# A change to a kernel

A Trainium2 kernel in raw Bass. Each change is traced through the code before it is run; then its result is given, and at the end why.

## The inputs

The reference program's inputs, by name, type and shape:

~~~text
x: float32 [3125, 256]
src: int32 [50000]
dst: int32 [50000]
edge_weight1: float32 [50000, 1]
L0_gnn_mW1: float32 [513, 256]
L0_gnn_mb1: float32 [256]
L0_gnn_ln_g: float32 [256]
L0_gnn_ln_b: float32 [256]
L0_gnn_mW2: float32 [256, 256]
L0_gnn_mb2: float32 [256]
L0_gnn_uW1: float32 [512, 256]
L0_gnn_ub1: float32 [256]
L0_gnn_uW2: float32 [256, 256]
L0_gnn_ub2: float32 [256]
L0_mix_Wqkv: float32 [1536, 256]
L0_mix_Wout: float32 [256, 512]
L0_mix_bout: float32 [256]
L0_ffn_gamma: float32 [256]
L0_ffn_beta: float32 [256]
L0_ffn_Wr: float32 [256, 8]
L0_ffn_br: float32 [8]
L0_ffn_W1: float32 [8, 256, 512]
L0_ffn_b1: float32 [8, 512]
L0_ffn_W2: float32 [8, 512, 256]
L0_ffn_b2: float32 [8, 256]
~~~

## The kernel

This version passes the check below. Parts that the changes do not touch are left out, as marked.

~~~python
import concourse.bass as bass
from concourse import mybir
from contextlib import ExitStack
F32 = mybir.dt.float32
F32R = mybir.dt.float32r
F16 = mybir.dt.float16
I32 = mybir.dt.int32
U32 = mybir.dt.uint32
U16 = mybir.dt.uint16
ALU = mybir.AluOpType
ACT = mybir.ActivationFunctionType
AX = mybir.AxisListType
EPS = 1e-5
ROUND = 12582912.0
RSQRT_MAGIC = 1597463007
class Steps:
    def __init__(self, engine, semaphore):
        self.engine, self.semaphore, self.count, self.turns = engine, semaphore, 0, None
    def did(self, instruction):
        instruction.then_inc(self.semaphore, 1)
        self.count += 1
    def join(self):
        self.engine.wait_ge(self.semaphore, self.count if self.turns is None else self.turns + self.count)
# ... lines 24 to 28 left out
def gps_layer(nc, x, src, dst, edge_weight1, mW1, mb1, ln_g, ln_b, mW2, mb2, uW1, ub1, uW2, ub2,
# ... lines 30 to 32 left out
    NP = 125
    NB = N // NP
    EC = E // NP
    KD = D // 128
    G = 2
# ... lines 38 to 46 left out
    UNITS = ((E + NB * GROUPS * (CHUNK - 1)) // CHUNK + NB * (UNIT_CHUNKS - 1)) // UNIT_CHUNKS
# ... lines 48 to 55 left out
    NE, _, HID = W1.shape
    HC = HID // 128
    TOPK = 2
    SLOT_TILES = (TOPK * N + NE * 127) // 128
    KT = TOPK * NB
# ... lines 61 to 68 left out
    with ctx:
        def sem(name):
            return ctx.enter_context(nc.semaphore(name))
# ... lines 72 to 76 left out
        def at(name, shape, dt, owner, byte=0):
            return nc.alloc_sbuf_tensor_at(name, shape, dt, offset=place[owner] + byte)
# ... lines 79 to 83 left out
        def inside(name, shape, dt, owner):
            t = at(name, shape, dt, owner, filled[owner])
            filled[owner] += nbytes(shape, dt)
            assert filled[owner] <= size_of[owner], (owner, name, filled[owner])
            return t
        NODE = NB * D * 4
# ... lines 90 to 100 left out
        res = at("res_t", [128, NB, D], F32, "res")
# ... lines 102 to 139 left out
        assert 2 * NODE >= 2 * GC * 4 * (128 + 4 * PLACES) + GC * 4 * PLACES
# ... lines 141 to 143 left out
        lane_e, place_e, dst_e, row_e = (at(n, [128, EC], F32, "work", 1600 * i)
                                         for i, n in enumerate(("lane_e_t", "place_e_t", "dst_e_t", "row_e_t")))
        w_hi_e, w_lo_e = (at(n, [128, EC], F32R, "work", 1600 * (4 + i)) for i, n in enumerate(("w_hi_e_t", "w_lo_e_t")))
        sort_sb = at("sort_sb_t", [128, GROUPS, RUNS, CHUNK, 4], F32, "edges")
        table_in = at("table_in_t", [128, LOADS, 512], F32, "work", 20480)
        bias_bc = at("bias_bc_t", [128, D], F32, "work", 32768)
        bout_bc = at("bout_bc_t", [128, D], F32, "work", 33792)
        wkv_nat = at("wkv_nat_t", [128, 2 * QC, D], F32, "work", 20480)
        wout_nat = at("wout_nat_t", [128, KD, NQ], F32, "work", 28672)
        dst_stage = [at(f"dst_stage{i}", [128, D], F32, "work", 1024 * i) for i in range(2)]
        kv_sq = at("kv_sq_t", [128, 2 * NQ], F32, "work", 2048)
        k_n = [at(f"k_n{i}", [128, NQ], F32, "work", 6144 + 2048 * i) for i in range(2)]
        v_n = [at(f"v_n{i}", [128, NQ], F32, "work", 10240 + 2048 * i) for i in range(2)]
        msg1 = at("msg1_t", [128, TURN, G, D], F32, "work")
        hotT = at("hotT_t", [128, 2, UE], F32R, "work", 20480)
        msg1n = at("msg1n_t", [128, 2, G, D], F32, "work", 22528)
        SPLIT = (KD * G - 1) * 128
        msg1T_hi = at("msg1T_hi_t", [128, 2, SPLIT], F32R, "work", 26624)
        msg1T_f = at("msg1T_f_t", [128, 2, 128], F32, "work", 29696)
        msg1T_lo = at("msg1T_lo_t", [128, 2, SPLIT], F32R, "weights")
        msg2 = at("msg2_t", [128, 2, G, D], F32, "work", 30720)
        aggT = [at(f"aggT{i}", [128, KD, 4, NP], F32, "work", 4096 * i) for i in range(2)]
        hidT = [at(f"hidT{i}", [128, KD, 4, NP], F32, "work", 8192 + 4096 * i) for i in range(2)]
        xm = at("xm_t", [128, NB, D], F32, "work")
        x2T = [at(f"x2T{i}", [128, KD, NP], F32, "work", NODE + 1024 * i) for i in range(2)]
        assert 8192 + 4096 * 2 <= NODE
        w1_sb = at("w1_sb_t", [128, NE, KD, HID], F32, "src_hi")
        b1_bc = at("b1_bc_t", [128, NE, HID], F32, "src_hi", 32768)
        w2_sb = at("w2_sb_t", [128, NE, HC, D], F32, "blocks")
        w2_rest = at("w2_rest_t", [128, NE, HC, D], F32R, "blocks")
        w2_lead = at("w2_lead_t", [128, NE, HC, D], F32R, "weights")
        b2_bc = at("b2_bc_t", [128, NE, D], F32, "blocks", 32768)
        slot_x = [at(f"slot_x{i}", [128, D], F32, "work", 1024 * i) for i in range(4)]
        slot_xT = [at(f"slot_xT{i}", [128, KD, 128], F32, "work", 4096 + 1024 * i) for i in range(2)]
        slot_h = [at(f"slot_h{i}", [128, HID], F32, "work", 6144 + 2048 * i) for i in range(2)]
        slot_hT = [at(f"slot_hT{i}", [128, HC, 128], F32R, "work", 10240 + 2048 * i) for i in range(2)]
        slot_hR = [at(f"slot_hR{i}", [128, HC, 128], F32R, "work", 24576 + 2048 * i) for i in range(2)]
        slot_y = [at(f"slot_y{i}", [128, D], F32, "work", 14336 + 1024 * i) for i in range(2)]
        slot_z = [at(f"slot_z{i}", [128, D], F32, "work", 16384 + 1024 * i) for i in range(2)]
        sum_a = at("sum_a_t", [128, N * D // 128], F32, "res")
        sum_b = at("sum_b_t", [128, N * D // 128], F32, "work")
        BATCH = 5
        tile_hot = at("tile_hot", [128, 2, BATCH, SLOT_TILES], F32, "work", NODE + 4480)
        tile_val = at("tile_val", [128, 2, BATCH, 2, SLOT_TILES], F32, "work", NODE)
        w = lambda n, s, t=F32: inside(n, s, t, "weights")
# ... lines 189 to 191 left out
        hot = at("hot_t", [128, TURN, G, 128], F32R, "weights", filled["weights"])
        wkvT = w("wkvT", [128, KD, 2 * NQ])
        wq_nat = w("wq_nat", [128, QC, D])
        ident_r = at("ident_r", [128, 128], F32R, "weights", filled["weights"] - 2048)
        w2_hi = at("w2_hi_t", [128, KD, D], F32R, "weights", filled["weights"])
# ... lines 197 to 207 left out
        earlier = s("earlier", [128, 128])
        ones = s("ones", [128, 128])
# ... lines 210 to 219 left out
        logit0 = s("logit0", [128, NE])
        eps2_col = s("eps2_col", [128, 1])
# ... lines 222 to 224 left out
        meanvar = s("meanvar", [128, NB, 2])
        rstd = s("rstd", [128, NB])
# ... lines 227 to 230 left out
        wmean = at("wmean", [128, KD * 2 * HEADS], F32, "work", 15360)
        lb_bc = at("lb_bc_t", [128, KD, 128], F32, "work", 17408)
        shift = at("shift_t", [128, D], F32, "work", 18432)
        beta_bc = at("beta_bc_t", [128, KD, 128], F32, "work", 14336)
# ... lines 235 to 240 left out
        nw_t = s("nw_t", [128, 2, G])
        place["w2c_raw"], size_of["w2c_raw"], filled["w2c_raw"] = place["weights"] + 4096, 2048, 0
        e = lambda n, sh, t=F32: inside(n, sh, t, "w2c_raw")
        est = e("est", [128, TURN, G, 6])
        emv = e("emv", [128, TURN, G, 2])
        nw_y = e("nw_y", [128, TURN, G])
        nw_b = e("nw_b", [128, TURN, G])
        nw_v = e("nw_v", [128, 2, G])
        nw_s = e("nw_s", [128, 2, G])
# ... lines 250 to 257 stand in the diff
        top_e = at("top_e", [128, NB, 8], U32, "edges", 6400)
        top_f = inside("top_f", [128, TOPK, NB], F32, "late")
        slot_i = inside("slot_i", [128, TOPK, NB], I32, "late")
# ... lines 261 to 267 stand in the diff
        e_til = inside("e_til", [128, NE], F32, "late")
        e_end = inside("e_end", [128, NE], F32, "late")
        e_le = at("e_le", [1, SLOT_TILES, NE], F32, "edges", 0)
        tile_f = inside("tile_f", [1, SLOT_TILES], F32, "late")
        tile_e = inside("tile_e", [1, SLOT_TILES], I32, "late")
        lane_hot = inside("lane_hot", [128, 2, BATCH, 128], F32, "late")
        slot_q = inside("slot_q", [128, 2, KT], I32, "late")
        lane_f = inside("lane_f", [128, KT], F32, "late")
        slot_t = inside("slot_t", [128, KT], F32, "late")
        from_row = inside("from_row", [128, SLOT_TILES], I32, "late")
        to_row = inside("to_row", [128, SLOT_TILES], I32, "late")
        no_token = inside("no_token", [128, SLOT_TILES], F32, "late")
        gate = inside("gate", [128, SLOT_TILES + 2], F32, "late")
        gate_now = inside("gate_now", [128, 4], F32, "late")
        ps = ctx.enter_context(nc.psum_tensor("ps", [128, 8, 512], F32))
        def bank(b, n=512, rows=128, first=0):
            return ps[0:rows, b, first:first + n]
        edges_in, x_in, mw1_in, bw_in = sem("edges_in"), sem("x_in"), sem("mw1_in"), sem("bw_in")
        wmix_in, small_in, upd_w_in, uw1_in = sem("wmix_in"), sem("small_in"), sem("upd_w_in"), sem("uw1_in")
        zeros_out, recs_in = sem("zeros_out"), sem("recs_in")
        consts, fills, sort_consts = sem("consts"), sem("fills"), sem("sort_consts")
        dve_step, act_step, pool_step = sem("dve_step"), sem("act_step"), sem("pool_step")
        wT_ps, wT_sb = sem("wT_ps"), sem("wT_sb")
        src_in, onehot_ok, place_ps, placed, prep_ps, prep_ok = (sem(n) for n in (
# ... lines 292 to 294 left out
        reached_ok, sort_in, sort_ps, sort_ok, chunk_ps, chunk_ok = (sem(n) for n in (
            "reached_ok", "sort_in", "sort_ps", "sort_ok", "chunk_ps", "chunk_ok"))
        scattered, table_ps = sem("scattered"), sem("table_ps")
        table_sb = sem("table_sb")
        var_ok, sd_ok, xn_ok, xnT_ps, xnT_sb = sem("var_ok"), sem("sd_ok"), sem("xn_ok"), sem("xnT_ps"), sem("xnT_sb")
        pads_ok, tab_ps, tab_sb, dst_sb = sem("pads_ok"), sem("tab_ps"), sem("tab_sb"), sem("dst_sb")
        dst_out = [sem(f"dst_out{i}") for i in range(2)]
        kv_ps, sq_sb, v_sb, ss_ok, kvsd_ok, kn_ok, dots_ps = (sem(n) for n in (
            "kv_ps", "sq_sb", "v_sb", "ss_ok", "kvsd_ok", "kn_ok", "dots_ps"))
        wrg_ok, router_ps, logit0_ok, hpre_ps, mixed_ps, mixed_ok, hpre_sb = (sem(n) for n in (
            "wrg_ok", "router_ps", "logit0_ok", "hpre_ps", "mixed_ps", "mixed_ok", "hpre_sb"))
        wkv_centered, diag_ok, mixP_ps, mixP_sb, mixG_ps, mixG_sb = (sem(n) for n in (
            "wkv_centered", "diag_ok", "mixP_ps", "mixP_sb", "mixG_ps", "mixG_sb"))
        row_in = [sem(f"row_in{k}") for k in range(TURN)]
        hot_ready, hotT_ps, hotT_sb, pre_ps, pre_sb, msg1_sb, msg1n_sb = (sem(n) for n in (
            "hot_ready", "hotT_ps", "hotT_sb", "pre_ps", "pre_sb", "msg1_sb", "msg1n_sb"))
        hot_weight, rstd_ok, newton_step = sem("hot_weight"), sem("rstd_ok"), sem("newton_step")
        msg1T_ps, msg1T_sb, msg1T_lo_sb, w2_split, msg2_ps, msg2_sb, sum_ps, sum_sb = (sem(n) for n in (
            "msg1T_ps", "msg1T_sb", "msg1T_lo_sb", "w2_split", "msg2_ps", "msg2_sb", "sum_ps", "sum_sb"))
        aggT_ps, aggT_sb, hid_ps, hid_pre, hid_sb, upd_ps, x2_ok = (sem(n) for n in (
            "aggT_ps", "aggT_sb", "hid_ps", "hid_pre", "hid_sb", "upd_ps", "x2_ok"))
        var2_ok, sd2_ok, rstd2_ok, xm_ok, x2T_ps, x2T_sb, logit_ps = (sem(n) for n in (
# ... lines 317 to 322 stand in the diff
        slot_in = [sem(f"slot_in{k}") for k in range(4)]
        added = [sem(f"added{i}") for i in range(2)]
        total_zero, gate_ok, sz_sb = sem("total_zero"), sem("gate_ok"), sem("sz_sb")
        sum_in, sum_ok = [sem(f"sum_in{g}") for g in range(5)], sem("sum_ok")
        sxT_ps, sxT_sb, sh_ps, sh_pre, sh_sb, shT_ps, shT_lead, shT_sb, sy_ps, sy_sb = (sem(n) for n in (
            "sxT_ps", "sxT_sb", "sh_ps", "sh_pre", "sh_sb", "shT_ps", "shT_lead", "shT_sb", "sy_ps", "sy_sb"))
        w2_lead_ok, w2_rest_ok = sem("w2_lead_ok"), sem("w2_rest_ok")
        stored = sem("stored")
# ... lines 331 to 333 left out
        CH = [list(range(t, min(t + 4, NB))) for t in range(0, NB, 4)]
        LAST = UNITS + 9
        PEEL = (UNITS // TURN - 1) * TURN
        def here(m, count):
            return not isinstance(m, int) or 0 <= m < count
# ... lines 339 to 346 left out
        def after(engine, semaphore, count):
            if not isinstance(count, int) or count > 0:
                engine.wait_ge(semaphore, count)
# ... lines 350 to 374 left out
        def flat(t):
# ... lines 376 to 379 left out
        def _(sp):
# ... lines 381 to 386 left out
            sp.dma_start(res[0:NP], x.rearrange("(p t) d -> p t d", p=NP)).then_inc(x_in, 16)
# ... lines 388 to 430 left out
            sp.dma_start(totals[0][0:N].rearrange("(p t) d -> p t d", p=NP), res[0:NP]).then_inc(total_in, 16)
            for i in range(2):
                sp.wait_ge(added[i], 8 * SLOT_TILES)
            for g in range(5):
                F = slice(PART * g, PART * (g + 1))
                sp.dma_start(sum_a[:, F], flat(totals[0])[:, F]).then_inc(sum_in[g], 16)
            for g in range(5):
                F = slice(PART * g, PART * (g + 1))
                sp.wait_ge(sum_ok, g + 1)
                sp.dma_start(flat(out)[:, F], sum_a[:, F]).then_inc(stored, 16)
            sp.wait_ge(stored, 80)
        @block.gpsimd
        def _(pool):
# ... lines 444 to 459 left out
            pool.memset(eps2_col[:], EPS * EPS).then_inc(consts, 1)
# ... lines 461 to 509 left out
            def edge_group(i, turn=TURN):
                for k in range(turn):
                    half = k // HALF
                    if k % HALF == 0:
                        some = min(HALF, turn - k)
                        for q in range(k, k + some):
                            after(pool, row_in[q], 32 * i)
                        st.did(pool.tensor_copy(stage_idx[:, half, 0:G * some],
                                                recs[:, bass.ds(G * (TURN * i + k), G * some), 0]))
                        st.join()
                    after(pool, msg1n_sb, TURN * (i - 1) + k + 1)
# ... lines 521 to 531 left out
                st.enter(i, 2, 2 + TURN)
                edge_group(i)
            st.leave(UNITS // TURN - 2)
            if UNITS % TURN:
# ... lines 536 to 549 stand in the diff
                    pool.indirect_dma_start(
                        out=slot_x[n % 4][:], out_offset=None, in_=xm_table,
                        in_offset=bass.IndirectOffsetOnAxis(from_row[:, n:n + 1], 0)).then_inc(slot_in[n % 4], 16)
            AHEAD = 8
# ... lines 554 to 558 left out
            for n in range(SLOT_TILES):
                pool.wait_ge(sz_sb, n + 1)
                after(pool, added[n % 2], 16 * (n // 2))
# ... lines 562 to 566 left out
        def _(pe):
            def turn(out_, in_, rows):
                return pe.transpose(out_, in_, ident[0:rows, 0:rows])
# ... lines 570 to 728 left out
            pe.wait_ge(hpre_sb, len(CH))
            blk = {}
            def edge_step(n, k):
# ... lines 732 to 782 left out
                if here(m_, UNITS):
# ... lines 784 to 788 left out
                    m.then_inc(sum_ps, 1)
# ... lines 790 to 793 left out
            def turn_sums(c):
                if c >= 1:
                    pe.wait_ge(aggT_sb, c)
                for k in range(KD):
                    for i, t in enumerate(CH[c]):
                        m = turn(bank(k, NP, first=i * NP), agg[0:NP, t, k * 128:k * 128 + 128], NP)
                m.then_inc(aggT_ps, 1)
            def hidden(c):
# ... lines 802 to 804 left out
                for f in range(KD):
                    for k in range(KD):
                        m = pe.matmul(bank(2 + f, len(CH[c]) * NP), uw1_sb[:, KD + k, f * 128:f * 128 + 128],
                                      aggT[c % 2][:, k, 0:len(CH[c]), :], start=(k == 0), stop=(k == KD - 1))
                m.then_inc(hid_ps, 1)
            def turn_x2(t):
                pe.wait_ge(x2_ok, t + 1)
                if t >= 1:
                    pe.wait_ge(x2T_sb, t)
                for k in range(KD):
                    m = turn(bank(6, NP, first=k * NP), res[0:NP, t, k * 128:k * 128 + 128], NP)
# ... lines 816 to 821 stand in the diff
                m.then_inc(logit_ps, 1)
            turn_sums(0)
            hidden(0)
            for c, blocks in enumerate(CH):
                if c + 1 < len(CH):
# ... lines 827 to 829 left out
                for i, t in enumerate(blocks):
                    if t >= 2:
                        pe.wait_ge(x2_ok, t - 1)
                    for f in range(KD):
                        m = pe.matmul(bank(4 + t % 2, D, rows=NP), hidT[c % 2][:, f, i, :], uw2_sb[:, f, :],
# ... lines 835 to 837 left out
                        turn_x2(t - 1)
                    if t >= 2:
                        route(t - 2)
            turn_x2(NB - 1)
# ... lines 842 to 850 stand in the diff
                    m = pe.matmul(bank(5, 2 * SLOT_TILES), lane_hot[0:NP, g % 2, c, :],
                                  tile_val[0:NP, g % 2, c].rearrange("p v s -> p (v s)"),
# ... lines 853 to 859 stand in the diff
                load_experts(mybir.EngineType.PE, ex, n, k)
                m_ = n
                if here(m_, SLOT_TILES):
                    pe.wait_ge(sxT_sb, m_ + 1)
                    after(pe, sh_pre, m_ - 1)
# ... lines 865 to 870 left out
                if here(m_, SLOT_TILES):
                    pe.wait_ge(slot_in[(k + 1) % 4], 16 * ((m_ - (k + 1) % 4) // 4) + 16 if isinstance(m_, int)
                               else (m_ - (k + 1) % 4) * 4 + 16)
                    after(pe, sxT_sb, m_)
# ... lines 875 to 878 left out
                if here(m_, SLOT_TILES):
                    pe.wait_ge(sh_sb, m_ + 1)
                    after(pe, shT_sb, m_ - 1)
                    for c in range(HC):
                        m = turn(bank(3 + (k + 1) % 2, 128, first=c * 128),
                                 slot_h[(k + 1) % 2][:, c * 128:c * 128 + 128], 128)
                    m.then_inc(shT_ps, 1)
# ... lines 886 to 891 stand in the diff
                        pe.matmul(bank(5 + k % 2, D), slot_hT[k % 2][:, c, :], w(w2_lead, c), start=(c == 0), stop=False)
                        pe.matmul(bank(5 + k % 2, D), slot_hT[k % 2][:, c, :], w(w2_rest, c), start=False, stop=False)
                        m = pe.matmul(bank(5 + k % 2, D), slot_hR[k % 2][:, c, :], w(w2_lead, c), start=False,
                                      stop=(c == HC - 1))
                    m.then_inc(sy_ps, 1)
            steps(pe, slots_step, -1, SLOT_TILES + 2, 2, SLOT_TILES // 4 - 1, 4)
        def stage_dst(act, t):
# ... lines 899 to 901 left out
            act.activation(dst_stage[t % 2][0:NP, :], bank(4 + t % 2, D, rows=NP), ACT.Copy).then_inc(dst_sb, 1)
        @block.scalar
        def _(act):
            A = act.activation
            act.wait_ge(wT_ps, 1)
            A(wkvT[:, 0, :], ps[:, 4:6, :].rearrange("p a n -> p (a n)"), ACT.Copy).then_inc(wT_sb, 1)
            act.wait_ge(wT_ps, 2)
            A(wkvT[:, 1, :], ps[:, 2:4, :].rearrange("p a n -> p (a n)"), ACT.Copy).then_inc(wT_sb, 1)
            act.wait_ge(wT_ps, 3)
            A(woutT[:].rearrange("p j n -> p (j n)"), ps[:, 0:2, :].rearrange("p a n -> p (a n)"), ACT.Copy)\
# ... lines 912 to 914 left out
            def reach(g):
                if g >= 2:
                    act.wait_ge(chunk_ps, g - 1)
                A(reached[0:NB + 1, g % 2], run_of[0:NB + 1], ACT.Sign, bias=group_o[0:NB + 1, g:g + 1]).then_inc(act_step, 1)
# ... lines 919 to 930 left out
            A(rstd[0:NP], meanvar[0:NP, :, 1], ACT.Sqrt, bias=eps_col[0:NP, :]).then_inc(sd_ok, 1)
# ... lines 932 to 938 left out
            for t in range(NB):
# ... lines 940 to 943 left out
                A(kv_sq[0:NP, :], ps[0:NP, b:b + 2, :].rearrange("p a n -> p (a n)"), ACT.Square).then_inc(sq_sb, 1)
                if t >= 2:
                    act.wait_ge(dots_ps, t - 1)
                A(v_n[t % 2][0:NP, :], ps[0:NP, b + 1, :], ACT.Copy).then_inc(v_sb, 1)
                act.wait_ge(ss_ok, t + 1)
                A(kv_ss[0:NP, :], kv_ss[0:NP, :], ACT.Sqrt, bias=eps_col[0:NP, :], scale=1.0 / HD).then_inc(kvsd_ok, 1)
# ... lines 950 to 952 left out
            for c in range(KD):
                act.wait_ge(mixG_ps, c + 1)
                A(mixG[:, c, :], bank(2 + c, D), ACT.Copy, scale=1.0 / N).then_inc(mixG_sb, 1)
# ... lines 956 to 968 left out
            def edge_step(n, k):
                m_ = n - 6
                if here(m_, UNITS):
# ... lines 972 to 974 left out
                    A(msg1T_f[:, k % 2], bank(3 + k % 2, 128, first=SPLIT), ACT.Copy).then_inc(msg1T_sb, 1)
                m_ = n - 5
                kk = (k - 5) % TURN
                if here(m_, UNITS):
                    act.wait_ge(rstd_ok, m_ // 2 + 1 if isinstance(m_, int) else pairs + (k - 5) // 2 + 1)
                    after(act, msg1T_ps, m_ - 1)
                    for j in range(G):
                        m = A(msg1n[:, (k + 1) % 2, j, :], msg1[:, kk, j, :], ACT.Identity,
                              bias=nw_b[:, kk, j:j + 1], scale=nw_y[:, kk, j:j + 1])
# ... lines 984 to 991 left out
                if here(m_, UNITS):
                    act.wait_ge(hotT_ps, m_ + 1)
                    after(act, pre_ps, m_ - 1)
                    A(hotT[0:HR, (k + 1) % 2, :], bank(0, UE, rows=HR), ACT.Copy).then_inc(hotT_sb, 1)
                if here(n, UNITS):
                    act.wait_ge(pre_sb, n + 1)
                    v = msg1[:, k].rearrange("p j n -> p (j n)")
                    A(v, v, ACT.Silu).then_inc(msg1_sb, 1)
# ... lines 1000 to 1008 left out
            def copy_sums(c):
# ... lines 1010 to 1012 left out
                A(aggT[c % 2][:, :, 0:len(CH[c]), :].rearrange("p k i n -> p k (i n)"), ps[:, 0:2, 0:len(CH[c]) * NP],
                  ACT.Copy).then_inc(aggT_sb, 1)
            def copy_x2(t):
                act.wait_ge(x2T_ps, t + 1)
# ... lines 1017 to 1022 stand in the diff
                    copy_sums(c + 1)
                act.wait_ge(hid_pre, c + 1)
                v = hidT[c % 2][:, :, 0:len(blocks), :]
                A(v, v, ACT.Silu).then_inc(hid_sb, 1)
# ... lines 1027 to 1039 stand in the diff
            for e in range(NE):
                A(w2_lead[:, e], w2_sb[:, e], ACT.Copy).then_inc(w2_lead_ok, 1)
            def slots_step(n, k):
                m_ = n - 3
                if here(m_, SLOT_TILES):
                    act.wait_ge(sy_sb, m_ + 1)
                    if k == 1:
                        after(act, gate_ok, n // 4 if isinstance(n, int) else group)
                    after(act, added[(k + 1) % 2], 8 * (m_ - (k + 1) % 2))
                    A(slot_z[(k + 1) % 2][:], slot_y[(k + 1) % 2][:], ACT.Copy,
                      scale=gate_now[:, (k + 3) % 4:(k + 3) % 4 + 1]).then_inc(sz_sb, 1)
                m_ = n + 1
                if here(m_, SLOT_TILES):
                    act.wait_ge(sxT_ps, m_ + 1)
                    after(act, sh_ps, m_ - 1)
                    for c in range(KD):
                        m = A(slot_xT[(k + 1) % 2][:, c, :], bank(0, 128, first=c * 128), ACT.Identity,
                              bias=beta_col[:, c:c + 1], scale=gamma_col[:, c:c + 1])
                    m.then_inc(sxT_sb, 1)
                m_ = n - 1
                if here(m_, SLOT_TILES):
                    act.wait_ge(shT_ps, m_ + 1)
                    after(act, sy_ps, m_ - 1)
                    A(slot_hT[(k + 1) % 2][:].rearrange("p c n -> p (c n)"), bank(3 + (k + 1) % 2), ACT.Copy)\
                        .then_inc(shT_lead, 1)
                if here(n, SLOT_TILES):
                    act.wait_ge(sh_pre, n + 1)
                    A(slot_h[k % 2][:], slot_h[k % 2][:], ACT.Gelu).then_inc(sh_sb, 1)
# ... lines 1068 to 1077 left out
            for g in range(5):
                F = slice(PART * g, PART * (g + 1))
                act.dma_start(sum_b[:, F], flat(totals[1])[:, F]).then_inc(sum_in[g], 16)
        @block.vector
        def _(dve):
            st = Steps(dve, dve_step)
            def step(ins):
                st.did(ins)
                st.join()
# ... lines 1087 to 1111 left out
            dve.tensor_copy(nw_t[B, 0, 0:1], group_k[B, 0:1]).then_inc(prep_ok, 1)
# ... lines 1113 to 1116 left out
            dve.tensor_copy(nw_t[B, 0, 0:1], unit_n[B]).then_inc(prep_ok, 1)
# ... lines 1118 to 1130 left out
            dve.scalar_tensor_tensor(group_d[C], units.broadcast_to([NB + 1, GROUPS]), float(UNIT_CHUNKS), group_c[C],
                                     ALU.mult, ALU.add).then_inc(prep_ok, 1)
            step(dve.tensor_tensor(unit_e[B], units[B], unit_n[B], ALU.add))
            dve.tensor_scalar(unit_le[B], iota[B, 0:UNITS], unit_e[B], None, ALU.is_ge).then_inc(prep_ok, 1)
            for b in range(NB):
                dve.wait_ge(place_ps, b + 1)
                after(dve, placed, b)
                dve.copy_predicated(place_f[R], onehot[R, b, :].bitcast(U16), bank(b % 4, EC, rows=NP)).then_inc(placed, 1)
                if b == 4:
                    dve.wait_ge(prep_ps, RUNS_D_PS)
                    step(dve.tensor_copy(group_n[C], bank(7, GROUPS, rows=NB + 1, first=352)))
                    dve.tensor_copy(nw_t[C, 0, 0:1], group_n[C, 0:1]).then_inc(prep_ok, 1)
                    dve.wait_ge(prep_ps, UNITS_PS)
                    step(dve.tensor_scalar(unit_blk[:], bank(6, UNITS, rows=1), float(NB - 1), None, ALU.min))
                    dve.memset(nw_t[:], 1.0).then_inc(prep_ok, 1)
# ... lines 1146 to 1182 left out
            dve.memset(nw_t[:], 0.0).then_inc(wrg_ok, 1)
# ... lines 1184 to 1192 left out
            dve.memset(nw_t[:], 0.0).then_inc(logit0_ok, 1)
            step(dve.memset(xnT[:, :, :, NP:128], 0.0))
            dve.memset(nw_t[:], 0.0).then_inc(pads_ok, 1)
# ... lines 1196 to 1205 left out
            dve.tensor_copy(nw_t[R, 0, 0:1], meanvar[R, 0, 0:1]).then_inc(var_ok, 1)
# ... lines 1207 to 1210 left out
            for t in range(NB):
                dve.tensor_scalar(xn[R, t, :], res[R, t, :], meanvar[R, t, 0:1], rstd[R, t:t + 1],
                                  ALU.subtract, ALU.mult).then_inc(xn_ok, 1)
# ... lines 1214 to 1222 left out
            dve.tensor_tensor(heads, heads, wmean[:].unsqueeze(2).broadcast_to([128, KD * 2 * HEADS, HD]),
                              ALU.subtract).then_inc(wkv_centered, 1)
            dve.wait_ge(upd_w_in, 48)
            step(dve.tensor_tensor(bias_bc[:], bias_bc[:], bout_bc[:], ALU.add))
            for t in range(NB):
# ... lines 1228 to 1239 left out
                dve.tensor_tensor(k_n[t % 2][R].rearrange("p (h d) -> p h d", d=HD),
                                  ps[R, b, :].rearrange("p (h d) -> p h d", d=HD),
                                  kv_rs[R].unsqueeze(2).broadcast_to([NP, HEADS, HD]), ALU.mult).then_inc(kn_ok, 1)
# ... lines 1243 to 1251 left out
            for t in range(NB):
                dve.wait_ge(mixed_ps, t + 1)
                dve.tensor_tensor(res[R, t, :], res[R, t, :], bank(t % 2, D, rows=NP), ALU.add).then_inc(mixed_ok, 1)
# ... lines 1255 to 1283 left out
            def edge_step(n, k, turn_rows):
# ... lines 1285 to 1290 left out
                if here(m_, UNITS):
                    after(dve, sum_ps, m_ - TURN + 1)
                    rows = recs[:, bass.ds(G * m_, G), 1:2]
                    dve.tensor_tensor(hot[:, kk, :, 0:NP], iota[:, 1:NP + 1].unsqueeze(1).broadcast_to([128, G, NP]),
                                      rows.broadcast_to([128, G, NP]), ALU.is_equal).then_inc(hot_ready, 1)
# ... lines 1296 to 1301 left out
                if here(m_, UNITS):
                    dve.wait_ge(sum_ps, m_ + 1)
                    after(dve, sum_sb, m_)
                    a = agg[0:NP, bass.ts(blk[k], 1), :].rearrange("p a n -> p (a n)")
                    dve.tensor_tensor(a, a, bank(7, D, rows=NP), ALU.add).then_inc(sum_sb, 1)
# ... lines 1307 to 1340 left out
            step(dve.tensor_tensor(w2_lo[:], w2c[:], w2_hi[:].bitcast(F32), ALU.subtract))
# ... lines 1342 to 1354 left out
            def add_hidden(c):
                blocks = CH[c]
# ... lines 1357 to 1359 left out
                for f in range(KD):
                    m = dve.tensor_tensor(hidT[c % 2][:, f, 0:len(blocks), :],
                                          bank(2 + f, len(blocks) * NP).rearrange("p (i n) -> p i n", n=NP),
                                          xnT[:, blocks[0]:blocks[0] + len(blocks), f, 0:NP], ALU.add)
# ... lines 1364 to 1369 stand in the diff
            for c, blocks in enumerate(CH):
# ... lines 1371 to 1376 stand in the diff
                        dve.wait_ge(x2_ok, t)
                        if t >= 2:
                            st.join()
# ... lines 1380 to 1403 stand in the diff
                st.did(dve.tensor_copy(top_f[R, k, :], top_e[R, :, k]))
# ... lines 1405 to 1429 stand in the diff
                                   AX.X, ALU.add))
            flat_i = slot_i[R].rearrange("p k t -> p (k t)")
            step(dve.tensor_copy(flat_i, slot_f[R].rearrange("p k t -> p (k t)")))
            st.did(dve.tensor_scalar(slot_q[R, 0], flat_i, 127, None, ALU.bitwise_and))
            st.did(dve.tensor_scalar(slot_q[R, 1], flat_i, 7, None, ALU.logical_shift_right))
            st.join()
            st.did(dve.tensor_copy(lane_f[R], slot_q[R, 0]))
            st.did(dve.tensor_copy(slot_t[R], slot_q[R, 1]))
            dve.wait_ge(exp_ok, 1)
# ... lines 1439 to 1445 stand in the diff
                    dve.wait_ge(list_read, g - 1)
                C = slice(BATCH * g, BATCH * g + BATCH)
                wide = lambda v, n: v[R, C].unsqueeze(2).broadcast_to([NP, BATCH, n])
                dve.tensor_tensor(lane_hot[R, g % 2], iota[R, 0:128].unsqueeze(1).broadcast_to([NP, BATCH, 128]),
                                  wide(lane_f, 128), ALU.is_equal).then_inc(list_ok, 1)
                step(dve.tensor_tensor(tile_hot[R, g % 2], wide(slot_t, SLOT_TILES),
                                       iota[R, 0:SLOT_TILES].unsqueeze(1).broadcast_to([NP, BATCH, SLOT_TILES]),
                                       ALU.is_equal))
                for v, value in enumerate((token, wgt_m)):
                    dve.tensor_tensor(tile_val[R, g % 2, :, v], tile_hot[R, g % 2], wide(value, SLOT_TILES), ALU.mult)                       .then_inc(list_ok, 1)
            step(dve.tensor_tensor(e_le[:], e_end[0:1].unsqueeze(1).broadcast_to([1, SLOT_TILES, NE]),
                                   iota[0:1, 0:SLOT_TILES].unsqueeze(2).broadcast_to([1, SLOT_TILES, NE]), ALU.is_le))
# ... lines 1458 to 1461 left out
            dve.wait_ge(list_read, KT // BATCH)
            listed = bank(5, 2 * SLOT_TILES)
            st.did(dve.tensor_scalar(from_row[:], listed[:, 0:SLOT_TILES], -1.0, 0.0, ALU.add, ALU.max))
            step(dve.tensor_scalar(no_token[:], listed[:, 0:SLOT_TILES], 0.0, spare_row[:], ALU.is_equal, ALU.mult))
# ... lines 1466 to 1468 left out
            st.join()
            dve.tensor_copy(gate_now[:], gate[:, 0:4]).then_inc(rows_ok, 1)
            for e in range(NE):
                dve.wait_ge(w2_lead_ok, e + 1)
                dve.tensor_tensor(w2_rest[:, e], w2_sb[:, e], w2_lead[:, e].bitcast(F32), ALU.subtract).then_inc(w2_rest_ok, 1)
# ... lines 1474 to 1476 left out
            def slots_step(n, k):
# ... lines 1478 to 1486 left out
                if here(m_, SLOT_TILES):
                    dve.wait_ge(shT_lead, m_ + 1)
                    after(dve, sy_ps, m_ - 1)
                    flat = lambda t: t[(k + 1) % 2][:].rearrange("p c n -> p (c n)")
# ... lines 1491 to 1527 left out
~~~

## The check

Each version is built for the chip and then run in the instruction-level simulator with its race detector on. The run must end, and the outputs must be finite and agree with the reference within bounds. A version can fail by a data race, a semaphore race, a deadlock, NaN or inf, wrong values, a read of memory that it has not written, or a refusal by the build. The simulator fills memory that was never written with NaN and refuses most reads of bytes that still belong to an earlier tile. The race detector takes semaphore waits and drains, with what follows from them, as order. Queue order serves between TensorE's matmuls and transposes, except in the row-tile case below; on another engine it does not order a compute instruction's write after an earlier compute instruction's read, whatever the distance. It also counts as data races, when nothing orders them, two engines on one PSUM bank and 32-partition quadrant, reads included; two matmuls from different row tiles of one tiling mode into one bank and quadrant; and two Pool instructions in which different Q7 cores both read or both write the same 16 partitions, the cores being counted from each operand's start partition. A wait on an engine's compute instruction covers its earlier compute instructions. Most reads of SBUF or PSUM bytes last written under another tensor's name are refused, padding included.

## Change 1, to the kernel above

~~~diff
--- before.py
+++ after.py
@@ -250,8 +250,10 @@
         nw_1 = e("nw_1", [128, 2, G])
         nw_2 = e("nw_2", [128, 2, G])
         nw_i = e("nw_i", [128, 2, G], I32)
+        row_n = at("row_n", [128, NE], F32, "edges", 1600)
+        row_0 = at("row_0", [128, NE], F32, "edges", 1632)
+        minus_half = at("minus_half", [128, 4], F32, "edges", 1664)
         hot_k = at("hot_k", [128, NE, KT], F32, "edges")
-        hot_c = at("hot_c", [128, NE, KT], F32, "edges", 1600)
         hot_p = at("hot_p", [128, NE, KT], F32, "edges", 3200)
         logits = at("logits", [128, NB, NE], F32, "edges", 4800)
         top_v = at("top_v", [128, NB, NE], F32, "edges", 5600)
@@ -261,7 +263,7 @@
         slot_f = inside("slot_f", [128, TOPK, NB], F32, "late")
         wgt = inside("wgt", [128, TOPK, NB], F32, "late")
         wtmp = inside("wtmp", [128, NB], F32, "late")
-        nbias = inside("nbias", [128, NB], F32, "late")
+        nbias = at("nbias", [128, NB], F32, "edges", 1696)
         e_cum = inside("e_cum", [128, NE], F32, "late")
         e_cnt = inside("e_cnt", [128, NE], F32, "late")
         e_int = inside("e_int", [128, NE], I32, "late")
@@ -317,6 +319,7 @@
             "var2_ok", "sd2_ok", "rstd2_ok", "xm_ok", "x2T_ps", "x2T_sb", "logit_ps"))
         gap_ok, exp_ok, hotk_ok, route_ps, tile_ok = (sem(n) for n in (
             "gap_ok", "exp_ok", "hotk_ok", "route_ps", "tile_ok"))
+        logit_ok = sem("logit_ok")
         token_ok, xm_out, total_in, list_ok, list_read, list_ps, rows_ok = (sem(n) for n in (
             "token_ok", "xm_out", "total_in", "list_ok", "list_read", "list_ps", "rows_ok"))
         w1_in, w2_in = sem("w1_in"), sem("w2_in")
@@ -536,14 +539,25 @@
                 edge_group(UNITS // TURN, UNITS % TURN)
             for m in range(UNITS - LATER, UNITS):
                 edge_weights(m, m % TURN)
+            pool.wait_ge(sum_ps, UNITS)
+            pool.memset(minus_half[:], -0.5).then_inc(token_ok, 1)
+            pool.wait_ge(token_ok, 1)
             pool.iota(token[:], [[0, TOPK], [1, NB]], base=1, channel_multiplier=NB,
                       allow_small_or_imprecise_dtypes=True).then_inc(token_ok, 1)
             pool.iota(spare_row[:], [[0, 1]], base=N + 1, channel_multiplier=1,
                       allow_small_or_imprecise_dtypes=True).then_inc(token_ok, 1)
-            for g in range(5):
+            def store_rows(g):
                 pool.wait_ge(xm_ok, 5 * (g + 1))
                 pool.dma_start(xm_table.rearrange("(p t) d -> p t d", p=NP)[:, 5 * g:5 * g + 5, :],
                                xm[0:NP, 5 * g:5 * g + 5, :]).then_inc(xm_out, 16)
+            for c in range(len(CH)):
+                T = slice(CH[c][0], CH[c][-1] + 1)
+                pool.wait_ge(var2_ok, c + 1)
+                pool.tensor_tensor(rstd[0:NP, T], rstd[0:NP, T], minus_half[0:NP, 0:len(CH[c])], ALU.pow).then_inc(sd2_ok, 1)
+                if c >= len(CH) - 3:
+                    store_rows(c - len(CH) + 3)
+            for g in range(3, 5):
+                store_rows(g)
             def fetch(n):
                 if n < SLOT_TILES:
                     after(pool, sxT_ps, n - 3)
@@ -816,6 +830,7 @@
                 m.then_inc(x2T_ps, 1)
             def route(t):
                 pe.wait_ge(x2T_sb, t + 1)
+                after(pe, logit_ok, t)
                 for k in range(KD):
                     m = pe.matmul(bank(7, NE, rows=NP, first=t * NE), x2T[t % 2][:, k, :], wrc[:, k, :],
                                   start=(k == 0), stop=(k == KD - 1))
@@ -842,9 +857,9 @@
             route(NB - 2)
             route(NB - 1)
             pe.wait_ge(hotk_ok, 1)
-            flat = hot_k[0:NP].rearrange("p e m -> p (e m)")
-            pe.matmul(bank(3, NE * KT, rows=NP), earlier[0:NP, 0:NP], flat, start=True, stop=True)
-            pe.matmul(bank(4, NE * KT, rows=NP), ones[0:NP, 0:NP], flat, start=True, stop=True).then_inc(route_ps, 1)
+            pe.matmul(bank(3, NE, rows=NP), earlier[0:NP, 0:NP], row_n[0:NP, :], start=True, stop=True)
+            pe.matmul(bank(3, NE, rows=NP, first=NE), ones[0:NP, 0:NP], row_n[0:NP, :], start=True, stop=True)\
+              .then_inc(route_ps, 1)
             for g in range(KT // BATCH):
                 pe.wait_ge(list_ok, 3 * (g + 1))
                 for c in range(BATCH):
@@ -853,7 +868,6 @@
                                   start=(g == 0 and c == 0), stop=(g == KT // BATCH - 1 and c == BATCH - 1))
                 m.then_inc(list_read, 1)
             pe.wait_ge(w1_in, 16 * (NE + 1))
-            pe.wait_ge(w2_rest_ok, NE)
             pe.wait_ge(tile_ok, 1)
             ex = {}
             def slots_step(n, k):
@@ -886,6 +900,8 @@
                 m_ = n - 2
                 if here(m_, SLOT_TILES):
                     pe.wait_ge(shT_sb, m_ + 1)
+                    if isinstance(m_, int) and m_ == 0:
+                        pe.wait_ge(w2_rest_ok, NE)
                     after(pe, sy_sb, m_ - 1)
                     w = lambda t, c: t[:, bass.ts(ex["late", k], 1), c, :].rearrange("p a n -> p (a n)")
                     for c in range(HC):
@@ -1017,6 +1033,11 @@
                 if t >= 2:
                     act.wait_ge(logit_ps, t - 1)
                 A(x2T[t % 2][:].rearrange("p k n -> p (k n)"), bank(6, KD * NP), ACT.Copy).then_inc(x2T_sb, 1)
+            def copy_xm(c):
+                act.wait_ge(rstd2_ok, c + 1)
+                for t in CH[c]:
+                    A(xm[0:NP, t, :], res[0:NP, t, :], ACT.Identity, bias=nbias[0:NP, t:t + 1], scale=rstd[0:NP, t:t + 1])\
+                        .then_inc(xm_ok, 1)
             copy_sums(0)
             for c, blocks in enumerate(CH):
                 if c + 1 < len(CH):
@@ -1027,13 +1048,11 @@
                 for t in blocks:
                     if t >= 1:
                         copy_x2(t - 1)
+                if c >= 2:
+                    copy_xm(c - 2)
             copy_x2(NB - 1)
-            act.wait_ge(var2_ok, 1)
-            A(rstd[0:NP], meanvar[0:NP, :, 1], ACT.Sqrt, bias=eps2_col[0:NP, :], scale=1.0 + EPS).then_inc(sd2_ok, 1)
-            act.wait_ge(rstd2_ok, 1)
-            for t in range(NB):
-                A(xm[0:NP, t, :], res[0:NP, t, :], ACT.Identity, bias=nbias[0:NP, t:t + 1], scale=rstd[0:NP, t:t + 1])\
-                    .then_inc(xm_ok, 1)
+            copy_xm(len(CH) - 2)
+            copy_xm(len(CH) - 1)
             act.wait_ge(gap_ok, 1)
             A(wtmp[0:NP], wtmp[0:NP], ACT.Exp).then_inc(exp_ok, 1)
             act.wait_ge(w2_in, 16 * (NE + 1))
@@ -1364,6 +1383,28 @@
                     if f == 0:
                         st.did(m)
                 m.then_inc(hid_pre, 1)
+            def raw_logits(t):
+                if t >= 0:
+                    dve.wait_ge(logit_ps, t + 1)
+                    dve.tensor_copy(logits[R, t, :], bank(7, NE, rows=NP, first=t * NE)).then_inc(logit_ok, 1)
+            def spread_of(c):
+                T = slice(CH[c][0], CH[c][-1] + 1)
+                st.join()
+                dve.tensor_scalar(rstd[R, T], meanvar[R, T, 1], 1.0 + EPS, EPS * EPS, ALU.mult, ALU.add).then_inc(var2_ok, 1)
+            def pick(c):
+                blocks, n = CH[c], len(CH[c])
+                T = slice(blocks[0], blocks[-1] + 1)
+                dve.wait_ge(sd2_ok, c + 1)
+                dve.wait_ge(logit_ok, blocks[-1] + 1)
+                dve.scalar_tensor_tensor(nbias[R, T], meanvar[R, T, 0], -1.0, rstd[R, T], ALU.mult, ALU.mult)\
+                   .then_inc(rstd2_ok, 1)
+                step(dve.tensor_tensor(logits[R, T], logits[R, T], rstd[R, T].unsqueeze(2).broadcast_to([NP, n, NE]), ALU.mult))
+                step(dve.tensor_tensor(logits[R, T], logits[R, T], logit0[R].unsqueeze(1).broadcast_to([NP, n, NE]), ALU.add))
+                for t in blocks:
+                    st.did(dve.max(top_v[R, t, :], logits[R, t, :]))
+                st.join()
+                for t in blocks:
+                    st.did(dve.max_index(top_e[R, t, :], top_v[R, t, :], logits[R, t, :]))
             dve.wait_ge(mixed_ok, NB)
             dve.wait_ge(hpre_sb, len(CH))
             add_hidden(0)
@@ -1371,6 +1412,7 @@
                 if c + 1 < len(CH):
                     add_hidden(c + 1)
                 for t in blocks:
+                    raw_logits(t - 3)
                     dve.wait_ge(upd_ps, t + 1)
                     dve.tensor_tensor(res[R, t, :], res[R, t, :], bank(4 + t % 2, D, rows=NP), ALU.add).then_inc(x2_ok, 1)
                     if t >= 1:
@@ -1380,24 +1422,20 @@
                         st.did(dve.bn_stats(stats[R, t - 1, :], res[R, t - 1, :]))
                         if t >= 2:
                             st.did(dve.bn_aggr(meanvar[R, t - 2, :], stats[R, t - 2, :]))
+                if c >= 2:
+                    pick(c - 2)
+                if c >= 1:
+                    spread_of(c - 1)
             dve.wait_ge(x2_ok, NB)
             step(dve.bn_stats(stats[R, NB - 1, :], res[R, NB - 1, :]))
             for t in (NB - 2, NB - 1):
                 st.did(dve.bn_aggr(meanvar[R, t, :], stats[R, t, :]))
             st.join()
-            dve.tensor_copy(nw_t[R, 0, 0:1], meanvar[R, 0, 0:1]).then_inc(var2_ok, 1)
-            dve.wait_ge(sd2_ok, 1)
-            step(dve.reciprocal(rstd[R], rstd[R]))
-            dve.scalar_tensor_tensor(nbias[R], meanvar[R, :, 0], -1.0, rstd[R], ALU.mult, ALU.mult).then_inc(rstd2_ok, 1)
-            dve.wait_ge(logit_ps, NB)
-            step(dve.tensor_tensor(logits[R], bank(7, NB * NE, rows=NP).rearrange("p (t e) -> p t e", e=NE),
-                                   rstd[R].unsqueeze(2).broadcast_to([NP, NB, NE]), ALU.mult))
-            step(dve.tensor_tensor(logits[R], logits[R], logit0[R].unsqueeze(1).broadcast_to([NP, NB, NE]), ALU.add))
-            for t in range(NB):
-                st.did(dve.max(top_v[R, t, :], logits[R, t, :]))
-            st.join()
-            for t in range(NB):
-                st.did(dve.max_index(top_e[R, t, :], top_v[R, t, :], logits[R, t, :]))
+            spread_of(len(CH) - 1)
+            for t in range(NB - 3, NB):
+                raw_logits(t)
+            pick(len(CH) - 2)
+            pick(len(CH) - 1)
             st.join()
             dve.tensor_tensor(wtmp[R], top_v[R, :, 1], top_v[R, :, 0], ALU.subtract).then_inc(gap_ok, 1)
             for k in range(TOPK):
@@ -1405,25 +1443,22 @@
             st.join()
             step(dve.tensor_tensor(hot_k[R], top_f[R].rearrange("p k t -> p (k t)").unsqueeze(1).broadcast_to([NP, NE, KT]),
                                    iota[R, 0:NE].unsqueeze(2).broadcast_to([NP, NE, KT]), ALU.is_equal))
-            dve.tensor_copy(nw_t[R, 0, 0:1], hot_k[R, 0, 0:1]).then_inc(hotk_ok, 1)
+            hk = hot_k[R].rearrange("p e m -> p (e m)")
+            hp = hot_p[R].rearrange("p e m -> p (e m)")
+            step(dve.tensor_tensor_scan(hp, hk, hk, 0.0, ALU.add, ALU.bypass))
+            st.did(dve.tensor_copy(row_n[R, 0:1], hot_p[R, 0:1, KT - 1]))
+            step(dve.tensor_tensor(row_n[R, 1:NE], hot_p[R, 1:NE, KT - 1], hot_p[R, 0:NE - 1, KT - 1], ALU.subtract))
+            dve.tensor_copy(nw_t[R, 0, 0:1], row_n[R, 0:1]).then_inc(hotk_ok, 1)
+            step(dve.scalar_tensor_tensor(row_0[R], hot_p[R, :, KT - 1], 1.0, row_n[R], ALU.add, ALU.subtract))
             dve.wait_ge(route_ps, 1)
-            hc = hot_c[R].rearrange("p e m -> p (e m)")
-            step(dve.tensor_copy(hc, bank(4, NE * KT, rows=NP)))
-            hp = hot_p[R].rearrange("p e m -> p (e m)")
-            step(dve.tensor_tensor_scan(hp, hc, hc, 0.0, ALU.add, ALU.bypass))
-            step(dve.tensor_copy(e_cum[R], hot_p[R, :, KT - 1]))
-            step(dve.tensor_copy(e_cnt[R, 0:1], e_cum[R, 0:1]))
-            step(dve.tensor_tensor(e_cnt[R, 1:NE], e_cum[R, 1:NE], e_cum[R, 0:NE - 1], ALU.subtract))
-            step(dve.tensor_tensor(e_cum[R], e_cum[R], e_cnt[R], ALU.subtract))
-            step(dve.tensor_scalar(e_cnt[R], e_cnt[R], 127.0, None, ALU.add))
+            step(dve.tensor_scalar(e_cnt[R], bank(3, NE, rows=NP, first=NE), 127.0, None, ALU.add))
             step(dve.tensor_copy(e_int[R], e_cnt[R]))
             step(dve.tensor_scalar(e_int[R], e_int[R], 7, None, ALU.logical_shift_right))
             step(dve.tensor_copy(e_til[R], e_int[R]))
             step(dve.tensor_tensor_scan(e_end[R], e_til[R], e_til[R], 0.0, ALU.add, ALU.bypass))
             step(dve.tensor_tensor(e_til[R], e_end[R], e_til[R], ALU.subtract))
-            step(dve.scalar_tensor_tensor(e_cum[R], e_til[R], 128.0, e_cum[R], ALU.mult, ALU.subtract))
-            step(dve.tensor_tensor(hp, hp, hc, ALU.subtract))
-            step(dve.tensor_tensor(hp, hp, bank(3, NE * KT, rows=NP), ALU.add))
+            step(dve.scalar_tensor_tensor(e_cum[R], e_til[R], 128.0, bank(3, NE, rows=NP), ALU.mult, ALU.add))
+            step(dve.tensor_tensor(e_cum[R], e_cum[R], row_0[R], ALU.subtract))
             step(dve.tensor_tensor(hot_p[R], hot_p[R], e_cum[R].unsqueeze(2).broadcast_to([NP, NE, KT]), ALU.add))
             step(dve.tensor_tensor(hot_p[R], hot_p[R], hot_k[R], ALU.mult))
             step(dve.tensor_reduce(slot_f[R].rearrange("p k t -> p (k t)"), hot_p[R].rearrange("p e m -> p m e"),
@@ -1439,7 +1474,7 @@
             step(dve.tensor_scalar(wgt[R, 0, :], wtmp[R], 1.0, None, ALU.add))
             step(dve.reciprocal(wgt[R, 0, :], wgt[R, 0, :]))
             step(dve.tensor_tensor(wgt[R, 1, :], wgt[R, 0, :], wtmp[R], ALU.mult))
-            dve.wait_ge(token_ok, 2)
+            dve.wait_ge(token_ok, 3)
             wgt_m = wgt[:].rearrange("p k t -> p (k t)")
             for g in range(KT // BATCH):
                 if g >= 2:
~~~

### Trace

1. Hunks in order.
 - Buffers: `hot_c` (edges 1600..3199) goes. `row_n` (edges 1600), `row_0` (1632) and `minus_half` (1664, 16 bytes) arrive.
 - `nbias` moves from "late" to edges 1696.
 - New semaphore `logit_ok`.
 - Pool: wait on `sum_ps`, memset of `minus_half`, `token_ok` now totals 3, `store_rows`, and one `pow` per chunk that increments `sd2_ok`.
 - PE: `route` waits on `logit_ok`; the two count matmuls both go to bank 3 (columns 0..NE-1 and NE..2NE-1); `w2_rest_ok` wait moves into `slots_step`.
 - ScalarE: `copy_xm(c)` per chunk; the Sqrt goes.
 - VectorE: `raw_logits`, `spread_of`, `pick`; counting by a row scan; `token_ok` wait is 3.

2. Sizes. NP = 125. `hot_p` at 3200 and `logits` at 4800 give NE*KT*4 = 1600, so NE*KT = 400. `logits` 800 bytes gives NB*NE = 200. BATCH = 5 and five `xm` stores of 5 blocks give NB = 25, NE = 8, KT = 50. CH has 7 chunks: six of 4, then [24]. `row_n` is 32 bytes (1600..1631), `row_0` 1632..1663, `minus_half` 1664..1679, `nbias` 100 bytes, 1696..1795. `hot_k` ends at 1600 and `hot_p` starts at 3200, so none overlaps. Later `e_le` at edges 0 holds SLOT_TILES*NE*4 bytes. With N = 3125, SLOT_TILES = (6250+1016)//128 = 56, giving 1792 bytes: it covers `row_n`, `row_0`, `minus_half` and `nbias` up to byte 1791, on partition 0.

3. Is the `e_le` write ordered behind all readers of those bytes? It runs on VectorE after `dve.wait_ge(list_read...)` of earlier groups. `row_n` is read by PE before `route_ps`, which VectorE awaits. `row_0` is read by VectorE under `step`. `minus_half` is read by Pool `pow`, each incrementing `sd2_ok`, awaited by `pick` up to 7. `nbias` is read by ScalarE in `copy_xm`, incrementing `xm_ok`. VectorE waits on `exp_ok`, which ScalarE raises after `copy_xm(6)`. A wait on a compute instruction covers that engine's earlier compute instructions, so this is ordered.

4. Do the old contents of edges conflict? `sort_sb` and perhaps recs or other edge data live there. `pool.wait_ge(sum_ps, UNITS)` precedes the memset, and PE's last sum matmul follows all units. Earlier VectorE logits writes were to edges 4800 onwards, after `mixed_ok`/`hpre_sb` and then `upd_ps`. `nbias` at 1696 is first written in `pick(0)`, behind `sd2_ok`, hence behind Pool's memset and the `sum_ps` wait. `logits` writes come after PE `logit_ps`, itself after all edges. `row_n` comes later still.

5. `token_ok`: memset makes it 1, Pool waits, iotas make 3; VectorE awaits 3. The wait orders the memset before the first `pow`. Is `xm` or `token` placement touched by earlier work? `token` is unchanged and issued later than before.

6. Pool `pow`. Operands `rstd[0:NP, T]` and `minus_half[0:NP, 0:n]` are SBUF f32, shapes [125, n], start partition 0, legal memory for GpSimd. Output is in place. Each core touches only its own 16 partitions. Value: (var*(1+EPS)+EPS²)^-0.5, the same as the old sqrt with bias EPS² followed by reciprocal. The var is nonnegative and the added EPS² keeps the base positive. Whether the builder takes `ALU.pow` for this instruction is not stated by the Trainium skill; the earlier Newton names suggest nothing either way, and no printed rule refuses it.

7. Does `rstd` keep an old reader? It was used in `xn`, long finished: VectorE wrote `xn`, and joins follow. `spread_of(0)` writes `rstd[0:4]` after `st.join()`. The `xn_ok` consumers lie earlier than `mixed_ok`; PE's turn of `xn` and the later chain to `mixed_ok` and `hpre_sb` cover the VectorE reads.

8. `meanvar` before `spread_of(c-1)`. At the end of chunk c=1, t has run to 7, so bn_aggr reached t-2 = 5. `spread_of(0)` needs 0..3. At c=6, t=24, bn_aggr reached 22; `spread_of(5)` needs 20..23. Is 23 missing? At c=6, `blocks`=[24]; the printed bn_aggr is for t-2 = 22. So block 23 is aggregated only after the loop, in `for t in (NB - 2, NB - 1)`, i.e. 23 and 24.

9. Following that: `spread_of(5)` is called at the end of c=6, where CH[5] = [20,21,22,23]. It reads `meanvar[R, 23, 1]` before the new `bn_aggr(23)`. What do these bytes hold? `meanvar` was filled by the earlier norm: `A(rstd[0:NP], meanvar[0:NP, :, 1], ACT.Sqrt...)` reads all 25 blocks, so block 23 holds the first norm's variance of x, which is finite and written. Is the value recomputed later? After the loop only `spread_of(len(CH) - 1)`, c=6, T = 24..24, is called. So `rstd[:,23]` keeps the stale variance.

10. Is the chunking right? `CH = [list(range(t, min(t + 4, NB))) for t in range(0, NB, 4)]`; NB=25 gives starts 0,4,...,24, seven chunks, the last with one block. NB = 25 is confirmed by `xm` stores of `5 * g` for g<5 and by `logits` filling 800 bytes only if NE = 8.11. Next, `copy_xm(c)` inside the chunk loop. `xm` is at "work" byte 0, block t at byte 1024t (D = 256). `aggT[i]` is at "work" 4096*i and `hidT[i]` at 8192 + 4096*i. So `xm` blocks 0..3 are the bytes of `aggT[0]`, 4..7 of `aggT[1]`, 8..11 of `hidT[0]`, 12..15 of `hidT[1]`. In the old code `xm` was written only after the whole loop.

12. ScalarE by hand. End of c=2: `copy_xm(0)` writes bytes 0..4095. Start of c=3: `copy_sums(4)` writes `aggT[0]`, 4000 bytes, over them. End of c=3: `copy_xm(1)` writes 4096..8191. c=4: `copy_sums(5)` overwrites those. End of c=4: `copy_xm(2)` lands on `hidT[0]`. c=5: `copy_sums(6)` rewrites part of `aggT[0]`, and VectorE's `add_hidden(6)` rewrites part of `hidT[0]`.

13. Could the store have taken the rows first? Pool reaches `store_rows(0)` only at c=4, after `pool.wait_ge(var2_ok, 5)`. That is `spread_of(4)`, after VectorE's chunk 5, whose `upd_ps` follows `hid_sb` of chunk 5, which ScalarE raises after `copy_sums(6)`. So on every schedule the DMA of `xm[0:NP, 0:5, :]` reads bytes last written under `aggT`.

14. Is there an unordered pair before it? `copy_xm(0)` against PE's read of `aggT[0]` in `hidden(2)`: its `rstd2_ok` wait lies behind chunk 2's finished updates. `copy_xm(2)` against `add_hidden(6)`: the latter needs `hid_ps`, which follows `copy_sums(6)`, issued behind `copy_xm(2)` on ScalarE. `copy_xm(0)` then `copy_sums(4)` are two writes by one engine; the stated detector rule names writes after reads, so this stays a lesser doubt.

15. Remaining places. `route(t)` waits `logit_ok` t, so bank 7 is never written during a VectorE read. At PE step t it needs `raw_logits(t-3)`, which VectorE issues before its wait on `upd_ps` t+1, so no cycle. `pick(c-2)` needs `pow` c-2, and Pool's `store_rows(0)` waits on `xm_ok` 5 from `copy_xm(1)`, already past. Bank 3 matmuls write disjoint columns, each start+stop, with nothing accumulating later. The count algebra, prefix minus row base plus earlier rows, agrees.

16. Weighing: the stale variance of block 23 would give finite wrong values at the end. The overwritten `xm` rows are met on every schedule at Pool's first store, where the simulator should refuse bytes that now belong to `aggT`. The forecast is a refused read of another tensor's data, with wrong values behind it.

Verdict before the run: it reads memory that it has not written, or goes out of bounds (chance of passing: 3 in 100).

### Result

The version failed with a data race.

~~~text
RaceCondition: Single-core race (core 0)
WRITE(aggT0_118) without proper synchronization with prior op WRITE(xm_t_122) which is Activation instruction #1785, but this WRITE is only synchronized with Activation instructions through #1783.
Prior Instruction I-7695 : ACT Activation wait:S[rstd2_ok]>=1 out=[dt.float32@xm_t_122_set:[[6400, 125], [1, 256]]] in=[dt.float32@res_t_49_set:[[6400, 125], [1, 256]], dt.float32@nbias_223_set:[[25, 125], [1, 1]], dt.float32@rstd_185_set:[[25, 125], [1, 1]], 0] func=ActivationFunctionType.Identity  update:S[xm_ok]++1
Current Instruction I-7701 : ACT Activation wait:S[hid_ps]>=3 out=[dt.float32@aggT0_118_set:[[1000, 128], [1, 1000]]] in=[dt.float32@ps_set:[[4096, 128], [512, 2], [1, 500]], 0, 1, 0] func=ActivationFunctionType.Copy  update:S[aggT_sb]++1
~~~

## Trying a fix

Step 12 found the overlap: the prior write of `xm_t`, waiting `rstd2_ok` >= 1, belongs to `copy_xm(0)`; the current write of `aggT0`, waiting `hid_ps` >= 3, is `copy_sums(4)`. The copies must follow the loop. Step 9's stale variance of block 23 is mended too.

~~~diff
--- before.py
+++ after.py
@@ -1049,9 +1049,7 @@
                     if t >= 1:
                         copy_x2(t - 1)
-                if c >= 2:
-                    copy_xm(c - 2)
             copy_x2(NB - 1)
-            copy_xm(len(CH) - 2)
-            copy_xm(len(CH) - 1)
+            for c in range(len(CH)):
+                copy_xm(c)
             act.wait_ge(gap_ok, 1)
             A(wtmp[0:NP], wtmp[0:NP], ACT.Exp).then_inc(exp_ok, 1)
@@ -1425,5 +1423,5 @@
                 if c >= 2:
                     pick(c - 2)
-                if c >= 1:
+                if 1 <= c < len(CH) - 1:
                     spread_of(c - 1)
             dve.wait_ge(x2_ok, NB)
@@ -1432,4 +1430,5 @@
                 st.did(dve.bn_aggr(meanvar[R, t, :], stats[R, t, :]))
             st.join()
+            spread_of(len(CH) - 2)
             spread_of(len(CH) - 1)
             for t in range(NB - 3, NB):
~~~

After `copy_x2(NB - 1)` the waits on `hid_pre` and `x2T_ps` cover every use of `aggT` and `hidT`, so `xm` keeps its rows. Counts of `xm_ok` and `var2_ok` stay in order. Pool now waits in `store_rows(0)` until the loop ends, but `pick(4)` needs only the fifth `pow`, issued before it, so no cycle appears. Block 23 gets its new variance. The untested `pow` and the new counting remain the main risk. Chance of passing: 80 in 100.

The patched version passed the check.

The pass shows that the two mends together are enough. No run tested either alone, and the version was not run on a chip. "The copies must follow the loop" is too wide: blocks 16 to 24 share no bytes with `aggT` or `hidT`. "`pick(4)` needs only the fifth `pow`" leaves out its `logit_ok` wait. The patch cures the overlap, but gives up copying `xm` during the chunk loop; the `pow` per chunk and the new counting stay.

## Why change 1 failed

The deciding rule comes from the message: queue order on ScalarE does not order two writes to the same bytes. A wait or a drain has to cover the earlier one. The lines at the head of `copy_sums` are left out, but by the message the write of `copy_sums(4)` is ordered only behind Activation instructions up to #1783, and the write of `copy_xm(0)` is #1785. Before the change, every `xm` write stood after the chunk loop, behind `rstd2_ok`, which VectorE raised only after `x2_ok` had reached NB.

The second fault has a rule of its own: order between instructions does not make a value current. A read placed before `bn_aggr` of its block takes the older variance without any race.

A chip would be harmed too: even with the two writes in order, the sums land on `xm` rows that Pool stores only after `var2_ok` reaches 5, so `xm_table` would receive wrong rows (not run).

The trace in hindsight. Step 14 reached the very pair, "`copy_xm(0)` then `copy_sums(4)` are two writes by one engine", and put it aside as "a lesser doubt". It read the check's rule as one for writes after reads only. The check grants queue order between TensorE's matmuls and transposes, except in the row-tile case, and between compute instructions of another engine, such as these two on ScalarE, takes waits and drains as order. That pair comes before Pool's `store_rows(0)`, so the race is met before the refused read of step 13.

Steps 12 and 13 found the overlap and the lost rows correctly. The stale variance of block 23 in steps 8 and 9 is real by the code: the patched version calls `spread_of(len(CH) - 2)` after block 23 is aggregated. The failing run stopped at the race and did not show the stale value. The "NE = 8.11" of step 10 is a false figure that changes nothing after it: 800 bytes over 25 blocks of 4-byte values is exactly 8, as step 2 has it.

To carry over. When a write moves earlier into a loop, list every buffer sharing its bytes that the loop still writes. Find a wait or a drain that covers the earlier write, even when both writes are on one engine; only between two TensorE matmuls or transposes, the row-tile case apart, does queue order serve.
